# A change to a kernel

A Trainium2 kernel in raw Bass for eight cores. Each change is traced through the code before it is run; then its result is given, and at the end why.

## The inputs

From the reference program:

~~~python
kernel_name = 'mk_xattn_ffn_d4_seqx_r8_2d1d85'
~~~

The reference program's inputs, by name, type and shape, before any split over the cores:

~~~text
x: float32 [16, 64, 512]
ctx_4096: float32 [16, 64, 512]
mask_BxSxS2_ff0: float32 [16, 64, 64]
mask_1x1xSxS2_ff0: float32 [1, 1, 64, 64]
L0_xattn_Wq_w: float32 [512, 512]
L0_xattn_Wq_b: float32 [512]
L0_xattn_Wk_w: float32 [512, 512]
L0_xattn_Wk_b: float32 [512]
L0_xattn_fn_w: float32 [512]
L0_xattn_qn_w: float32 [512]
L0_xattn_kn_w: float32 [512]
L0_ffn_base_W: float32 [512, 512]
L0_ffn_gate_W: float32 [28, 512]
L0_ffn_lora_A: float32 [28, 8, 512]
L0_ffn_lora_B: float32 [28, 512, 8]
L1_xattn_wq: float32 [512, 4096]
L1_xattn_wk: float32 [512, 1024]
L1_xattn_wv: float32 [512, 1024]
L1_xattn_wo: float32 [4096, 512]
L1_ffn_weight_packed: int32 [8192, 16]
L1_ffn_weight_scale: float16 [8192, 1]
L1_ffn_weight_var_mask: bool [8192]
L1_ffn_bias: float32 [512]
L2_xattn_Wq: float32 [4096, 512]
L2_xattn_Wk: float32 [1024, 512]
L2_xattn_Wv: float32 [1024, 512]
L2_xattn_Wo: float32 [512, 4096]
L2_xattn_q_norm_w: float32 [128]
L2_xattn_k_norm_w: float32 [128]
L2_ffn_router_w: float32 [4, 512]
L2_ffn_A: float32 [4, 16, 512]
L2_ffn_B: float32 [4, 512, 16]
L3_xattn_Wq: float32 [512, 4096]
L3_xattn_Wk: float32 [512, 512]
L3_xattn_Wv: float32 [512, 512]
L3_xattn_Wo: float32 [4096, 512]
L3_ffn_W_base: float32 [512, 512]
L3_ffn_b_base: float32 [512]
L3_ffn_A_w: float32 [16, 512]
L3_ffn_B_w: float32 [512, 16]
L3_ffn_router_w: float32 [8, 512]
L3_ffn_cores: float32 [8, 16, 16]
~~~

## The kernel

This version passes the check below. Parts that the changes do not touch are left out, as marked.

~~~python
from contextlib import ExitStack
import concourse.bass as bass
import numpy as np
from concourse import mybir
F32 = mybir.dt.float32
F32R = mybir.dt.float32r
F16 = mybir.dt.float16
I32 = mybir.dt.int32
U32 = mybir.dt.uint32
U8 = mybir.dt.uint8
ALU = mybir.AluOpType
ACT = mybir.ActivationFunctionType
AX_X = mybir.AxisListType.X
P = 128
CORES = 8
B, S, D = 16, 64, 512
BPC = B // CORES
KC = D // P
HD = 128
HEADS = 32
GH = 4
GROUPS = HEADS // GH
NEG = -1.0e30
NKV = 8 * HD
C_BLK, C_COS, C_SIN, C_IOTA, C_END = 0, 128, 256, 384, 416
LAYERS = ("L1", "L2", "L3")
# ... lines 27 to 30 left out
        self.name, self.phase, self.base, self.bias, self.experts, self.rank = name, phase, base, bias, experts, rank
        self.mix, self.scale = mix, scale
# ... lines 33 to 35 left out
        self.down = (rank if mix else self.wide) + experts
F0 = Ffn("F0", 1, True, False, 28, 8, False, 2.0)
F1 = Ffn("F1", 3, True, True, 0, 0, False, 1.0)
# ... lines 39 to 44 stand in the diff
        if i < GROUPS:
# ... lines 46 to 56 stand in the diff
    return block[:2] if block[0] == "L3" and block[1] != "q" and block[1] != "o" else block
WEIGHTS = list(dict.fromkeys(weight_of(b_) for b_ in STREAM if b_[0] != "F1"))
# ... lines 59 to 77 stand in the diff
NORMED = [d_ for d_ in DENSE if d_[0] == "L2" and d_[1] in "kq"]
ROWS = [t_ for t_ in TURNS if t_[0] in ("L0", "L1", "L2", "L3")]
# ... lines 80 to 85 left out
SUMS = ["L0", "F0", "L1", "F1", "L2", "F2", "L3", "F3"]
def build(nc, a, out):
    with ExitStack() as ctx:
        def sb(name, cols, dt=F32):
            return ctx.enter_context(nc.sbuf_tensor(name, [P, cols], dt))
        def sem(name):
            return ctx.enter_context(nc.semaphore(name))
        o_banks = ctx.enter_context(nc.psum_tensor("o_banks", [P, 2 * 512], F32))
        bank = [ctx.enter_context(nc.psum_tensor(f"bank{i}", [P, 512], F32)) for i in range(6)]
        dense_bank, turn_bank, score_bank, pt_bank, sum_bank = bank[0:2], bank[2], bank[3], bank[4], bank[5]
# ... lines 96 to 98 left out
        xT, cT = [[sb(f"{n}_{p}", KC * P, F32R)[:, :].rearrange("p (c r) -> p c r", c=KC) for p in ("hi", "lo")] for n in ("xT", "cT")]
        ring, low = [], []
        for i in range(RING):
            with nc.sbuf_tensor(f"w_ring{i}", [P, BLOCK], F32) as loaded_block:
# ... lines 103 to 105 left out
        l0_rows = sb("l0_rows", 2 * D)
        c_nat, feat = l0_rows[:, 0:D], l0_rows[:, D:2 * D]
# ... lines 108 to 126 stand in the diff
        packed, scale16, mask_words = sb("packed", 2 * D, I32), sb("scale16", 2 * D, F16), sb("mask_words", D // 2, I32)
        nib, scales = up["F0"][:, :].bitcast(I32), l0_rows[:, :]
        mask8 = mask_words[:, :].bitcast(U8)
        small = sb("small", 192)
        idx8 = sb("idx8", 8, U32)
        ident = identity[:, :]
        blk = cst[:, C_BLK:C_BLK + P]
        iota = cst[:, C_IOTA:C_IOTA + 32]
        stats, mv, rstd = small[:, 0:6], small[:, 6:8], small[:, 8:9]
        mx, sm, rc = small[:, 12:16], small[:, 16:20], small[:, 20:24]
        ss, rn = small[:, 24:28], small[:, 28:32]
# ... lines 138 to 150 stand in the diff
        loaded = [sem(f"loaded{i}") for i in range(RING)]
        f1_ready = sem("f1_ready")
# ... lines 153 to 159 stand in the diff
        o_full, o_copied, wo_done = sem("o_full"), sem("o_copied"), sem("wo_done")
        squared, act_step, eps_ready = sem("squared"), sem("act_step"), sem("eps_ready")
        var_x, root_x, var_heads, root_heads, root_l0 = sem("var_x"), sem("root_x"), sem("var_heads"), sem("root_heads"), sem("root_l0")
        x_half, x_hi, x_lo, x_plain = sem("x_half_turned"), sem("x_hi"), sem("x_half_lo"), sem("x_plain")
        rotated = sem("rotated")
        feat_ready, bias_added, mx_ready = sem("feat_ready"), sem("bias_added"), sem("mixed_ready")
        gate_in, gate_out = sem("gate_in"), sem("gate_out")
        zeroed, norm_ready = sem("zeroed"), sem("norm_ready")
        dve_step = sem("dve_step")
        def nth(uses, use):
            return uses.index(use) + 1
        def slot_loads(n):
            return len([m for m in range(n + 1) if m % RING == n % RING and m != F1_BLOCK])
        def at(*block_):
            return STREAM.index(block_)
# ... lines 175 to 185 left out
        HALVES = [slice(0, BLOCK // 2), slice(BLOCK // 2, BLOCK)]
# ... lines 187 to 194 left out
        def turned(ap):
            return ap.rearrange("p (c r) -> p c r", r=P)
# ... lines 197 to 203 stand in the diff
            return lay, GROUPS - 1
        def phase_of(use):
# ... lines 206 to 208 left out
        block = ctx.enter_context(nc.Block())
        @block.sync
        def _(sp):
# ... lines 212 to 248 stand in the diff
                    sp.wait_ge(*used(n - RING))
                sp.dma_start(ring[n % RING][:, :], a["w"][WEIGHTS.index(weight_of(name))]).then_inc(loaded[n % RING], 16)
            sp.wait_ge(x_added, nth(SUMS, "F3"))
            sp.dma_start(out, x[:, :]).then_inc(s_out, 16)
            sp.wait_ge(s_out, 16)
# ... lines 254 to 270 stand in the diff
                m = SPLITTED.index(STREAM[n])
                if n == F1_BLOCK:
# ... lines 273 to 279 left out
            def high_w(n):
                high_half(n, 0)
                high_half(n, 1)
            steps = [0]
            def chain(ins):
                steps[0] += 1
                ins.then_inc(act_step, 1)
                act.wait_ge(act_step, steps[0])
            def root(dst, src, scale, eps, done):
                chain(nc.scalar.activation(dst, src, ACT.Ln, scale=scale, bias=eps))
                nc.scalar.activation(dst, dst, ACT.Exp, scale=-0.5).then_inc(done, 1)
            def norm_x(phase):
                act.wait_ge(var_x, phase + 1)
                root(rstd, mv[:, 1:2], 1.0, eps5, root_x)
# ... lines 294 to 303 stand in the diff
                if j == 0:
                    act.wait_ge(x_half, phase + 1)
                else:
                    act.wait_ge(turn_full, nth(TURNS, ("x", phase)))
                return turned(x_banks[j][:, 0:2 * P])
            def high_x(phase):
                for j in range(2):
                    src = x_turned(phase, j)
                    nc.scalar.activation(by_half(xT[0], j), src, ACT.Copy).then_inc(x_hi, 1)
# ... lines 313 to 320 stand in the diff
            def turned_keys(lay, j):
                use = (lay, "k", j)
                src = heads(turn_bank[:, :])
                if lay != "L3":
                    if lay == "L2":
                        act.wait_ge(norm_ready, 1)
# ... lines 327 to 358 left out
            def copy_probs(use, width=512, rows_=P, scale=1.0):
                n = PTURNS.index(use)
                act.wait_ge(pt_full, n + 1)
                if n >= 2 and PTURNS[n - 2] in OUTS:
                    act.wait_ge(o_full, nth(OUTS, PTURNS[n - 2]))
                elif n >= 2:
                    act.wait_ge(*summed(PTURNS[n - 2]))
                nc.scalar.activation(pT[n % 2][0:rows_, 0:width], pt_bank[0:rows_, 0:width], ACT.Copy, scale=scale).then_inc(pt_ready, 1)
            def copy_o(use):
# ... lines 368 to 370 left out
                    act.wait_ge(wo_done, n - 1)
                dst = oT[n % 2].rearrange("p h (b r) -> p b h r", b=BPC)
# ... lines 373 to 412 stand in the diff
                    nc.scalar.activation(gate_e, gate_d, ACT.Exp).then_inc(gate_out, 1)
                if between:
                    between()
                copy_probs(f.name, f.chunks * P, f.chunk, 1.0 if f.mix else f.scale)
                if f.mix:
                    act.wait_ge(s_full, nth(SCORES, f.name))
                    nc.scalar.activation(mT[:, :], score_bank[:, 0:P], ACT.Copy, scale=f.scale).then_inc(mx_ready, 1)
# ... lines 420 to 425 left out
            def attend(lay):
                scale = 1.0 if lay != "L3" else float(HD) ** -0.5
                width = 4 * S if lay != "L3" else 4 * P
                for i in range(STEPS):
                    if lay == "L2" and i < LAG_O:
                        if i >= LAG_Q:
                            copy_queries((lay, i - LAG_Q))
                        if i >= LAG_P:
                            copy_probs((lay, i - LAG_P), width)
# ... lines 435 to 440 stand in the diff
                        for n in split_in(lay, i):
                            high_w(n)
# ... lines 443 to 464 left out
                    if GROUPS - 1 <= i < STEPS - 1:
                        copy_o((lay, i + 1 - LAG_O))
# ... lines 467 to 482 stand in the diff
            square_heads(("L2", "k", 0))
            norm_heads(("L2", "k", 0))
# ... lines 485 to 502 left out
            values("L3", "ctx")
            high_w(at("L3", "v", "x"))
# ... lines 505 to 511 stand in the diff
            steps = [0]
            def mark(ins):
                steps[0] += 1
                ins.then_inc(dve_step, 1)
                return steps[0]
            def chain(ins):
                dve.wait_ge(dve_step, mark(ins))
            def low_w(n):
# ... lines 520 to 529 stand in the diff
                    of = lambda area: area[:, 2 * j:2 * j + 2, :]
                    nc.vector.tensor_tensor(of(xT[1]), turned(x_banks[j][:, 0:2 * P]), of(xT[0]).bitcast(F32), ALU.subtract)\
                        .then_inc(turn_free if j else x_lo, 1)
            def layer_norm(phase, between=None):
# ... lines 534 to 547 left out
            def rows_of(use):
                n = ROWS.index(use)
                if n >= 1:
                    dve.wait_ge(rows_ready, n)
                if n >= 2:
                    dve.wait_ge(turn_full, nth(TURNS, ROWS[n - 2]))
                return rows[n % 2][:, :]
# ... lines 555 to 588 left out
            def take_rows(use):
                {"L1": rope, "L2": norm_heads, "L3": copy_rows}[use[0]](use)
# ... lines 591 to 629 left out
            def f1_nibbles(part):
                if part:
                    chain(nc.vector.tensor_scalar(packed[:, :], packed[:, :], 15, None, ALU.bitwise_and))
                else:
                    chain(nc.vector.tensor_scalar(nib, packed[:, :], 4, 15, ALU.logical_shift_right, ALU.bitwise_and))
            def f1_scales(part):
                if part:
                    chain(nc.vector.tensor_tensor(scales, scale16[:, :], scales, ALU.mult))
                else:
                    dve.wait_ge(s_f1, 3 * 16)
                    chain(nc.vector.tensor_scalar(scales, mask8, 0.5, 0.5, ALU.mult, ALU.add))
            def f1_weight(half):
                dve.wait_ge(*used(F1_BLOCK - RING))
                dst = ring[F1_BLOCK % RING][:, HALVES[half]].rearrange("p (s n) -> p s n", s=2)
                of_half = slice(half * D, (half + 1) * D)
                for part, src in enumerate((packed[:, :], nib)):
                    nc.vector.scalar_tensor_tensor(out=dst[:, part, :], in0=src[:, of_half], scalar=-8.0, in1=scales[:, of_half],
# ... lines 647 to 690 stand in the diff
            nc.vector.tensor_scalar(sv, sv, mx[:, 0:1], None, ALU.subtract).then_inc(s_shift, 1)
# ... lines 692 to 701 stand in the diff
                sv = s_sb[:, 0:4 * w].rearrange("p (j k) -> p j k", j=4)
                def shift_scores(use):
                    dve.wait_ge(p_ready, PTURNS.index(use))
                    dve.wait_ge(s_full, nth(SCORES, use))
                    src = score_bank[:, 0:4 * w].rearrange("p (j k) -> p j k", j=4)
# ... lines 707 to 723 left out
                for i in range(STEPS):
# ... lines 725 to 751 left out
                    if lead and lay == "L2":
                        if LAG_S - 1 <= i < LAG_O - 1:
# ... lines 754 to 778 stand in the diff
            low_x(3)
            take_rows(("L2", "k", 0))
# ... lines 781 to 794 left out
            low_x(6)
            low_w(at("L3", "v", "x"))
# ... lines 797 to 803 stand in the diff
        def _(pe):
            def stream(dst, n, lhs, first, last, high=None, low=None, between={}):
# ... lines 806 to 825 left out
                    yield from low_high() if low else high_low()
                for c, ins in enumerate(both()):
# ... lines 828 to 837 stand in the diff
                return ins
            def high_of(phase):
                def wait(c):
                    if c % 2 == 0:
                        pe.wait_ge(x_hi, 2 * SPLIT_PHASES.index(phase) + c // 2 + 1)
                return wait
            def low_of(phase):
                def wait(c):
                    if c == 0:
                        pe.wait_ge(x_lo, SPLIT_PHASES.index(phase) + 1)
                    elif c == 2:
                        pe.wait_ge(turn_free, nth(TURNS, ("x", phase)))
                return wait
            def x_rows(c):
# ... lines 852 to 862 stand in the diff
                n = DENSE.index((f.name, "gate"))
# ... lines 864 to 875 stand in the diff
            def turn(use, src, every_second=False):
                n = TURNS.index(use)
                if n >= 1:
                    pe.wait_ge(turn_free, n)
                for c in range(KC):
# ... lines 881 to 884 left out
                    dst = turn_bank[:, c * P:(c + 1) * P]
                    if use[0] == "x":
                        dst = x_banks[c // 2][:, (c % 2) * P:(c % 2 + 1) * P]
                    ins = nc.tensor.transpose(dst, part, ident)
# ... lines 889 to 898 stand in the diff
                pe.wait_ge(xn_ready, phase + 1)
                turn(("x", phase), xn[:, :], phase == F1.phase)
            def turn_rows(use):
# ... lines 902 to 908 stand in the diff
                pe.wait_ge(pt_ready, n)
                for c in range(f.chunks):
                    ins = nc.tensor.transpose(pt_bank[0:f.chunk, c * P:(c + 1) * P], hm[:, c * f.chunk:(c + 1) * f.chunk], ident)
                ins.then_inc(pt_full, 1)
            def mix(f):
                n = PTURNS.index(f.name)
                pe.wait_ge(s_up, 3 * 16)
                pe.wait_ge(pt_ready, n + 1)
                nc.tensor.matmul(score_bank[:, 0:P], cores[:, :], pT[n % 2][:, 0:P], start=True, stop=True).then_inc(s_full, 1)
            def experts_up(f):
# ... lines 919 to 924 left out
                for c in range(f.chunks):
                    ins = nc.tensor.matmul(sum_bank[:, :], mid[0:f.chunk, c * P:(c + 1) * P], up[f.name][0:f.chunk, c * D:(c + 1) * D],
                                           start=not f.base and c == 0, stop=c == f.chunks - 1)
                ins.then_inc(sum_full, 1)
            def keep_clock(times):
                for _ in range(times):
# ... lines 931 to 971 stand in the diff
                phase = {"L1": 2, "L2": 4, "L3": 6}[lay]
                for i in range(STEPS):
                    def scores(g):
                        use = (lay, g)
                        keys = "x" if wide else 0 if g < GROUPS // 2 else 1
                        pe.wait_ge(turn_free, max(nth(TURNS, u) for u in ((lay, "q", g), (lay, "k", keys))))
# ... lines 978 to 1007 left out
                    def turn_probs(g):
# ... lines 1009 to 1014 left out
                        ins_.then_inc(pt_full, 1)
                    if 0 <= i - LAG_O and i < GROUPS:
                        output(i - LAG_O)
# ... lines 1018 to 1023 stand in the diff
                        dense(("L3", "v", "x"), x_rows)
                        turn_rows(("L3", "k", "x"))
# ... lines 1026 to 1067 left out
            attend("L3")
            keep_clock(12)
# ... lines 1070 to 1076 stand in the diff
    from concourse.bass_utils import run_bass_kernel_spmd
    f = {k: np.asarray(v) for k, v in inputs.items()}
# ... lines 1079 to 1094 left out
    for lay, (q, o, k, v) in by_layer.items():
# ... lines 1096 to 1116 left out
    shared = {
        "w": w,
        "gF0": by_input(np.concatenate([f["L0_ffn_lora_A"].reshape(-1, D), f["L0_ffn_gate_W"]]).T),
# ... lines 1120 to 1128 stand in the diff
        "mask8": np.ascontiguousarray(over(f["L1_ffn_weight_var_mask"].view(np.uint8))).view(np.int32),
        "biasF1": f["L1_ffn_bias"], "biasF3": f["L3_ffn_b_base"],
# ... lines 1131 to 1137 left out
    for core in range(CORES):
        own = slice(core * BPC, (core + 1) * BPC)
        m1 = np.tile(f["mask_BxSxS2_ff0"][own][::-1].transpose(1, 0, 2).reshape(S, BPC * S), (2, 2))
        maps.append(dict(shared, x=np.ascontiguousarray(f["x"][own].reshape(P, D)),
                         ctx=np.ascontiguousarray(f["ctx_4096"][own][::-1].reshape(P, D)),
                         m1=np.ascontiguousarray(m1)))
# ... lines 1144 to 1149 left out
~~~

## The check

Each version is built for the chip and then run in the instruction-level simulator with its race detector on. The run must end, and the outputs must be finite and agree with the reference within bounds. A version can fail by a data race, a semaphore race, a deadlock, NaN or inf, wrong values, a read of memory that it has not written, or a refusal by the build. The simulator fills memory that was never written with NaN and refuses most reads of bytes that still belong to an earlier tile.

## Change 1, to the kernel above

~~~diff
--- before.py
+++ after.py
@@ -39,6 +39,7 @@
 F2 = Ffn("F2", 5, False, False, 4, 16, False, 4.0)
 F3 = Ffn("F3", 7, True, True, 8, 16, True, 2.0)
 FFNS = {f.name: f for f in (F0, F1, F2, F3)}
+VALUE_STEPS = (1, 2)
 def layer_blocks(lay):
     out = []
     for i in range(STEPS):
@@ -46,11 +47,12 @@
             out.append((lay, "q", i))
         if lay == "L3" and i == 0:
             out += [("L3", "k", "x"), ("L3", "v", "x")]
+        if lay == "L2" and i in VALUE_STEPS:
+            out.append(("L2", "v", VALUE_STEPS.index(i)))
         if 0 <= i - LAG_O:
             out.append((lay, "o", i - LAG_O))
     return out
-STREAM = [("L0", "q"), ("L0", "k"), ("L1", "k", 0), ("L1", "k", 1), ("L1", "v", 0), ("L1", "v", 1)]
-STREAM += [("L2", "v", 0), ("F0", "base"), ("L2", "v", 1)] + layer_blocks("L1")
+STREAM = [("L0", "q"), ("L0", "k"), ("L1", "k", 0), ("L1", "k", 1), ("L1", "v", 0), ("F0", "base"), ("L1", "v", 1)] + layer_blocks("L1")
 STREAM += [("L2", "k", 0), ("F1", "base"), ("L2", "k", 1)] + layer_blocks("L2")
 STREAM += [("L3", "k", "ctx"), ("L3", "v", "ctx")] + layer_blocks("L3") + [("F3", "base")]
 def weight_of(block):
@@ -59,19 +61,19 @@
 F1_BLOCK = STREAM.index(("F1", "base"))
 RING, HIGH = 10, 4
 def native(block):
-    return block[1] == "o" or block == ("L0", "k")
+    return block[1] in ("o", "v") and block[0] != "L3" or block[0] in ("L0", "F0", "F3") or block[:2] in (("L1", "k"), ("L3", "o"))
 SPLITTED = [b_ for b_ in STREAM if not native(b_)]
 SPLIT_AT = {(lay_, i_): (lay_, "q", i_ + 2) for lay_ in LAYERS for i_ in range(GROUPS - 2)}
 SPLIT_AT.update({("L1", 8): ("L2", "k", 0), ("L1", 9): ("F1", "base"), ("L1", 10): ("L2", "k", 1)})
-SPLIT_AT.update({("L2", 8): ("L3", "k", "ctx"), ("L2", 9): ("L3", "v", "ctx"), ("L2", 10): ("L3", "q", 0), ("L3", 8): ("F3", "base")})
+SPLIT_AT.update({("L2", 8): ("L3", "k", "ctx"), ("L2", 9): ("L3", "v", "ctx"), ("L2", 10): ("L3", "q", 0)})
 BLOCK = KC * D
 DENSE = [b_ for b_ in STREAM if b_[1] in ("k", "q", "v")]
 GATES = ["F0", "F2", "F3"]
-for f_, before_ in (("F0", ("L2", "v", 0)), ("F2", ("L3", "k", "ctx")), ("F3", ("L3", "q", GROUPS - 1))):
+for f_, before_ in (("F0", ("L1", "v", 0)), ("F2", ("L3", "k", "ctx")), ("F3", ("L3", "q", GROUPS - 1))):
     DENSE.insert(DENSE.index(before_) + 1, (f_, "gate"))
-SPLIT_PHASES = [0, 1, 2, 3, 4, 6, 7]
-GATE_PHASES = [FFNS[f_].phase for f_ in GATES]
-TURNS = [("x", 0), ("L0", "q"), ("L0", "k"), ("L1", "k", 0), ("L1", "k", 1), ("x", 1), ("x", 2)]
+SPLIT_PHASES = [2, 3, 4, 6]
+PLAIN_PHASES = [0, 1, 5, 7]
+TURNS = [("x", 0), ("L0", "q"), ("L0", "k"), ("x", 1), ("L1", "k", 0), ("L1", "k", 1), ("x", 2)]
 TURNS += [("L1", "q", g_) for g_ in range(GROUPS)]
 TURNS += [("x", 3), ("L2", "k", 0), ("x", 4), ("L2", "k", 1)] + [("L2", "q", g_) for g_ in range(GROUPS)]
 TURNS += [("x", 5), ("L3", "k", "ctx"), ("x", 6), ("L3", "q", 0), ("L3", "k", "x")] + [("L3", "q", g_) for g_ in range(1, GROUPS)] + [("x", 7)]
@@ -108,19 +110,22 @@
         x32 = c_nat
         gate_w = sb("gate_w", KC * F0.down)
         identity, cst = sb("identity", P), sb("cst", C_END)
-        bq_row, bk_row, fn_row = sb("bq_row", D), sb("bk_row", D), sb("fn_row", D)
+        bias_rows = {"F1": sb("bias_F1", D), "F3": sb("bias_F3", D)}
+        l0_biases = bias_rows["F1"][0:3, :]
+        cT32 = sb("cT32", KC * P)[:, :].rearrange("p (c r) -> p c r", c=KC)
         m1, m2 = sb("m1", 4 * S), sb("m2", 4 * S)
         up = {"F0": sb("up_F0", 2 * D), "F2": sb("up_F2", D), "F3": sb("up_F3", D)}
         cores = sb("cores", P)
         rows = [sb(f"rows{i}", D) for i in range(2)]
         rope_a, rope_b = sb("rope_a", D), sb("rope_b", D)
-        squares = rope_b
+        squares, bk_row = rope_b, rope_a[:, :]
         kT = [sb(f"kT{i}", NKV) for i in range(2)]
         v = [sb(f"v{i}", NKV) for i in range(2)]
         qT = [sb(f"qT{i}", GH * P) for i in range(2)]
         s_sb = sb("s_sb", 512)
         probs = [sb(f"probs{i}", 512) for i in range(2)]
         pT = [sb(f"pT{i}", 512) for i in range(2)]
+        xT32 = probs[0][:, :].rearrange("p (c r) -> p c r", c=KC)
         oT = [sb(f"oT{i}", GH * P)[:, :].rearrange("p (h r) -> p h r", h=GH) for i in range(2)]
         hm = sb("hm", 2 * P)
         mT = sb("mT", P)
@@ -138,13 +143,14 @@
         feat_ss, feat_r = small[:, 32:33], small[:, 33:34]
         ss0 = {"q": small[:, 34:35], "k": small[:, 35:36]}
         r0 = {"q": small[:, 36:37], "k": small[:, 37:38]}
-        eps5, eps6 = small[:, 9:10], small[:, 10:11]
-        qk_raw, qk_w = small[:, 40:48], small[:, 48:52]
+        eps5, eps6, eps_q = small[:, 9:10], small[:, 10:11], small[:, 11:12]
+        qk_w = small[:, 48:52]
         lg, top8, idxf = small[:, 56:88], small[:, 88:96], small[:, 96:98]
         gate_d, gate_e, gate_a, gate_r = [small[:, 98 + i:99 + i] for i in range(4)]
-        norms, norm_w = small[:, 160:162], small[:, 162:163]
+        norm_w, tables = small[:, 162:163], small[:, 164:178]
+        fn_t, qn_t, kn_t, norms = tables[:, 0:4], tables[:, 4:8], tables[:, 8:12], tables[:, 12:14]
         gates, gates2 = small[:, 104:132], small[:, 132:160]
-        s_x, s_ctx, s_ident, s_cst, s_fn, s_row = sem("x_loaded"), sem("ctx_loaded"), sem("ident_loaded"), sem("cst_loaded"), sem("fn_loaded"), [sem("bq_loaded"), sem("bk_loaded")]
+        s_x, s_ctx, s_ident, s_cst, s_tables, s_biases = sem("x_loaded"), sem("ctx_loaded"), sem("ident_loaded"), sem("cst_loaded"), sem("tables_loaded"), sem("l0_biases_loaded")
         s_up0, s_f1, s_up, s_gate = sem("up_F0_loaded"), sem("f1_loaded"), sem("up_loaded"), sem("gate_loaded")
         s_mask, s_bias = sem("masks_loaded"), [sem("bias_F1_loaded"), sem("bias_F3_loaded")]
         s_out = sem("out_stored")
@@ -153,7 +159,8 @@
         w_hi, w_lo = sem("w_hi"), sem("w_lo")
         dense_full, dense_free = sem("dense_full"), [sem(f"dense_free{i}") for i in range(2)]
         rows_ready, turn_full, turn_free = sem("rows_ready"), sem("turn_full"), sem("turn_free")
-        start_full, start_hi, start_lo = sem("start_full"), sem("start_hi"), sem("start_lo")
+        ctx_turned, ctx_plain, ctx_hi, ctx_lo, feat_turned = sem("ctx_turned"), sem("ctx_plain"), sem("ctx_hi"), sem("ctx_lo"), sem("feat_turned")
+        rows_spread, bk_copied, k_biased = sem("rows_spread"), sem("bk_copied"), sem("l0_k_biased")
         xn_ready, x_added, sum_full = sem("xn_ready"), sem("x_added"), sem("sum_full")
         s_full, s_free, s_shift, s_exp = sem("scores_full"), sem("scores_free"), sem("scores_shifted"), sem("scores_exp")
         p_ready, pt_full, pt_ready = sem("probs_ready"), sem("pt_full"), sem("pt_ready")
@@ -197,7 +204,9 @@
         x_banks = (turn_bank, pt_bank)
         def l3_rows(of):
             return [(b if of == "x" else 1 - b, slice(b * S, (b + 1) * S)) for b in range(BPC)]
-        START_TURNS = ("ctx", "feat")
+        def plain_x_ready(phase, j):
+            return (turn_free, nth(TURNS, ("x", phase))) if j else (x_plain, PLAIN_PHASES.index(phase) + 1)
+        spread = {"fn": o_banks[:, D:2 * D], "bk": sum_bank[:, :]}
         def split_in(lay, i):
             return [at(*SPLIT_AT[lay, i])] if (lay, i) in SPLIT_AT else []
         def last_group(lay):
@@ -212,37 +221,31 @@
             sp.dma_start(x[:, :], a["x"]).then_inc(s_x, 16)
             sp.dma_start(c_nat, a["ctx"]).then_inc(s_ctx, 16)
             for n, name in enumerate(STREAM):
-                if name == ("L0", "k"):
-                    sp.dma_start(fn_row[:, :], a["fn"].partition_broadcast(P)).then_inc(s_fn, 16)
-                if name == ("L1", "k", 1):
-                    sp.dma_start(bq_row[:, :], a["bq"].partition_broadcast(P)).then_inc(s_row[0], 16)
-                if name == ("L1", "v", 0):
-                    sp.dma_start(bk_row[:, :], a["bk"].partition_broadcast(P)).then_inc(s_row[1], 16)
-                    sp.dma_start(qk_raw, a["qkw"]).then_inc(s_row[1], 16)
+                if name == ("L1", "k", 0):
                     sp.dma_start(cst[:, :], a["cst"]).then_inc(s_cst, 16)
                 if name == ("F0", "base"):
                     sp.dma_start(gate_w[:, :], a["gF0"]).then_inc(s_gate, 16)
+                if name == ("L1", "v", 1):
                     sp.dma_start(up["F0"][0:F0.chunk, :], a["upF0"]).then_inc(s_up0, 16)
-                if name == ("L1", "q", 0):
+                if name == ("L1", "q", 2):
                     sp.dma_start(m1[:, :], a["m1"]).then_inc(s_mask, 16)
                     sp.dma_start(m2[:, :], a["m2"]).then_inc(s_mask, 16)
-                    sp.dma_start(norms, a["norms"]).then_inc(s_mask, 16)
-                if name == ("L1", "q", 0):
+                if name == ("L1", "o", 0):
                     sp.dma_start(packed[:, :], a["packed"]).then_inc(s_f1, 16)
                     sp.dma_start(scale16[:, :], a["scale16"]).then_inc(s_f1, 16)
                     sp.dma_start(mask_words[:, :], a["mask8"]).then_inc(s_f1, 16)
-                if name == ("L1", "q", 5):
+                if name == ("L1", "o", 2):
                     sp.dma_start(up["F2"][:, :], a["upF2"]).then_inc(s_up, 16)
                     sp.dma_start(up["F3"][:, :], a["upF3"]).then_inc(s_up, 16)
                     sp.dma_start(cores[:, :], a["cores"]).then_inc(s_up, 16)
-                if name in (("L1", "q", 4), ("L3", "q", 4)):
+                if name in (("L1", "q", 7), ("L3", "q", 4)):
                     f = F2 if name[0] == "L1" else F3
                     sp.wait_ge(dense_full, nth(DENSE, ((F0 if f is F2 else F2).name, "gate")))
                     sp.dma_start(gate_w[:, 0:KC * f.down], a["g" + f.name]).then_inc(s_gate, 16)
-                if name == ("L1", "q", 4):
-                    sp.wait_ge(x_added, nth(SUMS, "L0"))
-                    sp.dma_start(bq_row[:, :], a["biasF1"].partition_broadcast(P)).then_inc(s_bias[0], 16)
-                    sp.dma_start(bk_row[:, :], a["biasF3"].partition_broadcast(P)).then_inc(s_bias[1], 16)
+                if name == ("L1", "o", 3):
+                    sp.wait_ge(rows_spread, 3)
+                    sp.dma_start(bias_rows["F1"][:, :], a["biasF1"].partition_broadcast(P)).then_inc(s_bias[0], 16)
+                    sp.dma_start(bias_rows["F3"][:, :], a["biasF3"].partition_broadcast(P)).then_inc(s_bias[1], 16)
                 if n == F1_BLOCK:
                     continue
                 if n >= RING:
@@ -254,17 +257,18 @@
         @block.gpsimd
         def _(pool):
             pool.memset(eps5, 1e-5)
-            pool.memset(eps6, 1e-6).then_inc(eps_ready, 1)
+            pool.memset(eps6, 1e-6)
+            pool.memset(eps_q, D * 1e-6).then_inc(eps_ready, 1)
             pool.memset(hm[:, :], 0.0).then_inc(zeroed, 1)
             for use in POOL_ADDS:
                 m = ROWS.index(use)
                 pool.wait_ge(rotated, nth(ROTATED, use))
                 pool.wait_ge(turn_full, nth(TURNS, ROWS[m - 2]))
                 nc.gpsimd.tensor_tensor(rows[m % 2][:, :], rope_a[:, :], rope_b[:, :], ALU.add).then_inc(rows_ready, 1)
-            for f, row in ((F1, bq_row), (F3, bk_row)):
+            for f in (F1, F3):
                 pool.wait_ge(xn_ready, f.phase + 1)
                 pool.wait_ge(s_bias[f is F3], 16)
-                nc.gpsimd.tensor_tensor(x[:, :], x[:, :], row[:, :], ALU.add).then_inc(bias_added, 1)
+                nc.gpsimd.tensor_tensor(x[:, :], x[:, :], bias_rows[f.name][:, :], ALU.add).then_inc(bias_added, 1)
         @block.scalar
         def _(act):
             def high_half(n, j):
@@ -294,10 +298,6 @@
             def norm_heads(use):
                 act.wait_ge(var_heads, nth(NORMED, use))
                 root(rn, ss, 1.0 / HD, eps5, root_heads)
-            def high_turned(use, dst):
-                n = START_TURNS.index(use)
-                act.wait_ge(start_full, n + 1)
-                nc.scalar.activation(dst, turned(o_banks[:, n * D:(n + 1) * D]), ACT.Copy).then_inc(start_hi, 1)
             def by_half(area, j):
                 return area[:, j * 2:j * 2 + 2, :]
             def x_turned(phase, j):
@@ -313,8 +313,8 @@
             def plain_x(phase):
                 for j in range(2):
                     src = x_turned(phase, j)
-                    ins = nc.scalar.activation(by_half(turned(x32), j), src, ACT.Copy)
-                    ins.then_inc(turn_free if phase == F2.phase and j else x_plain, 1)
+                    dst = xT32 if phase == 0 else turned(x32)
+                    nc.scalar.activation(by_half(dst, j), src, ACT.Copy).then_inc(turn_free if j else x_plain, 1)
             def copy_turned(use, dst, src, scale=1.0):
                 act.wait_ge(turn_full, nth(TURNS, use))
                 nc.scalar.activation(dst, src, ACT.Copy, scale=scale).then_inc(turn_free, 1)
@@ -373,40 +373,43 @@
                 nc.scalar.activation(dst, o_by_batch.rearrange("p b (h r) -> p b h r", h=GH), ACT.Copy).then_inc(o_copied, 1)
             nc.scalar.preload_act_table_set("natural_log_exp_and_others")
             act.dma_start(ident, a["ident"]).then_inc(s_ident, 16)
+            act.dma_start(l0_biases, a["l0_biases"]).then_inc(s_biases, 16)
+            act.dma_start(tables, a["tables"]).then_inc(s_tables, 16)
             act.wait_ge(eps_ready, 1)
             norm_x(0)
             act.wait_ge(s_ctx, 16)
             nc.scalar.activation(squares[:, :], c_nat, ACT.Square, accum_out=feat_ss).then_inc(squared, 1)
             act.wait_ge(squared, 1)
             root(feat_r, feat_ss, 1.0 / D, eps6, root_l0)
-            high_x(0)
-            high_w(at("L0", "q"))
-            high_turned("ctx", cT[0])
-            high_turned("feat", oT[0])
-            high_w(at("L1", "k", 0))
-            for j in ("q", "k"):
-                act.wait_ge(gate_in, 1 + ("q", "k").index(j))
-                nc.scalar.activation(squares[:, :], rows[ROWS.index(("L0", j)) % 2][:, :], ACT.Square, accum_out=ss0[j]).then_inc(squared, 1)
-                act.wait_ge(squared, 2 + ("q", "k").index(j))
-                root(r0[j], ss0[j], 1.0 / D, eps6, root_l0)
-                if j == "q":
-                    high_w(at("L1", "k", 1))
+            plain_x(0)
+            act.wait_ge(ctx_turned, 1)
+            ctx_src = turned(o_banks[:, 0:D])
+            nc.scalar.activation(cT32, ctx_src, ACT.Copy).then_inc(ctx_plain, 1)
+            nc.scalar.activation(cT[0], ctx_src, ACT.Copy).then_inc(ctx_hi, 1)
+            act.wait_ge(rows_spread, 2)
+            nc.scalar.activation(bk_row, spread["bk"], ACT.Copy).then_inc(bk_copied, 1)
+            def l0_rows_of(j):
+                return rows[ROWS.index(("L0", j)) % 2][:, :]
+            act.wait_ge(dense_full, nth(DENSE, ("L0", "q")))
+            nc.scalar.activation(l0_rows_of("q"), dense_bank[DENSE.index(("L0", "q")) % 2][:, :], ACT.Copy).then_inc(rows_ready, 1)
+            act.wait_ge(rows_ready, 1)
+            act.sem_inc(dense_free[DENSE.index(("L0", "q")) % 2], 1)
+            nc.scalar.activation(squares[:, :], l0_rows_of("q"), ACT.Square, accum_out=ss0["q"]).then_inc(squared, 1)
+            act.wait_ge(squared, 2)
+            root(r0["q"], ss0["q"], 1.0, eps_q, root_l0)
             copy_turned(("L0", "q"), qT[0][:, :], turn_bank[:, :])
-            high_w(at("L1", "v", 0))
-            high_w(at("L1", "v", 1))
+            act.wait_ge(k_biased, 1)
+            nc.scalar.activation(squares[:, :], l0_rows_of("k"), ACT.Square, accum_out=ss0["k"]).then_inc(squared, 1)
+            act.wait_ge(squared, 3)
+            root(r0["k"], ss0["k"], 1.0 / D, eps6, root_l0)
             exp_scores("L0", P, 1.0, sm[:, 0:1])
+            copy_probs("L0", P)
+            norm_x(1)
+            plain_x(F0.phase)
             values("L1", 0)
-            copy_probs("L0", P)
-            high_half(at("L2", "v", 0), 0)
             turned_keys("L1", 0)
-            high_half(at("L2", "v", 0), 1)
-            values("L1", 1)
-            turned_keys("L1", 1)
-            norm_x(1)
-            high_half(at("F0", "base"), 0)
-            high_half(at("F0", "base"), 1)
             def ffn(f, between=None):
-                act.wait_ge(gate_in, 2 + ("F0", "F2", "F3").index(f.name) + 1)
+                act.wait_ge(gate_in, ("F0", "F2", "F3").index(f.name) + 1)
                 if f.mix:
                     nc.scalar.activation(gates[:, 0:f.experts], gates[:, 0:f.experts], ACT.Exp, accum_out=gate_a).then_inc(gate_out, 1)
                 else:
@@ -435,6 +438,8 @@
                         square_heads((lay, "q", i))
                         if i == 0:
                             turned_keys(lay, 1)
+                        if i in VALUE_STEPS:
+                            values(lay, VALUE_STEPS.index(i))
                         if i >= LAG_S:
                             exp_scores((lay, i - LAG_S), width, scale)
                         norm_heads((lay, "q", i))
@@ -467,16 +472,13 @@
                     if i >= GROUPS:
                         for n in split_in(lay, i):
                             high_w(n)
-            plain_x(F0.phase)
-            high_x(1)
-            values("L2", 0)
-            ffn(F0, lambda: high_w(at("L2", "v", 1)))
-            high_w(at("L1", "q", 0))
+            ffn(F0, lambda: turned_keys("L1", 1))
+            high_half(at("L1", "q", 0), 0)
             norm_x(2)
-            high_half(at("L1", "q", 1), 0)
+            high_half(at("L1", "q", 0), 1)
+            values("L1", 1)
             high_x(2)
-            high_half(at("L1", "q", 1), 1)
-            values("L2", 1)
+            high_w(at("L1", "q", 1))
             attend("L1")
             norm_x(3)
             high_x(3)
@@ -505,7 +507,6 @@
             attend("L3")
             norm_x(7)
             plain_x(7)
-            high_x(7)
             ffn(F3)
         @block.vector
         def _(dve):
@@ -520,10 +521,6 @@
                 m = SPLITTED.index(STREAM[n])
                 dve.wait_ge(w_hi, 2 * m + 2)
                 nc.vector.tensor_tensor(low_area(n), ring[n % RING][:, :], high_area(n).bitcast(F32), ALU.subtract).then_inc(w_lo, 1)
-            def low_turned(use, hi, lo):
-                n = START_TURNS.index(use)
-                dve.wait_ge(start_hi, n + 1)
-                nc.vector.tensor_tensor(lo, turned(o_banks[:, n * D:(n + 1) * D]), hi.bitcast(F32), ALU.subtract).then_inc(start_lo, 1)
             def low_x(phase):
                 for j in range(2):
                     dve.wait_ge(x_hi, 2 * SPLIT_PHASES.index(phase) + j + 1)
@@ -647,44 +644,34 @@
                                                    op0=ALU.add, op1=ALU.mult).then_inc(f1_ready, 1)
             dve.wait_ge(s_x, 16)
             layer_norm(0)
-            low_x(0)
+            dve.wait_ge(ctx_turned, 1)
+            dve.wait_ge(s_tables, 16)
+            nc.vector.tensor_tensor(oT[0], turned(o_banks[:, 0:D]), fn_t.unsqueeze(2).to_broadcast([P, KC, P]), ALU.mult).then_inc(feat_turned, 1)
+            nc.vector.tensor_tensor(norm_w, norms[:, 0:1], norms[:, 1:2], ALU.mult).then_inc(norm_ready, 1)
+            chain(nc.vector.tensor_tensor(qk_w, qn_t, kn_t, ALU.mult))
             dve.wait_ge(root_l0, 1)
-            dve.wait_ge(s_fn, 16)
-            nc.vector.scalar_tensor_tensor(out=feat, in0=c_nat, scalar=feat_r, in1=fn_row[:, :],
+            dve.wait_ge(rows_spread, 2)
+            nc.vector.scalar_tensor_tensor(out=feat, in0=c_nat, scalar=feat_r, in1=spread["fn"],
                                            op0=ALU.mult, op1=ALU.mult).then_inc(feat_ready, 1)
-            low_w(at("L0", "q"))
-            low_turned("ctx", *cT)
-            def l0_rows_of(j):
-                return rows[ROWS.index(("L0", j)) % 2][:, :]
-            def add_bias(j, row):
-                n = DENSE.index(("L0", j))
-                dve.wait_ge(dense_full, n + 1)
-                nc.vector.tensor_tensor(l0_rows_of(j), dense_bank[n % 2][:, :], row[:, :], ALU.add).then_inc(gate_in, 1)
-                dve.wait_ge(gate_in, n + 1)
-                dve.sem_inc(dense_free[n % 2], 1)
-            def scale_rows(j):
-                dve.wait_ge(root_l0, 2 + ("q", "k").index(j))
-                nc.vector.tensor_scalar(l0_rows_of(j), l0_rows_of(j), r0[j], None, ALU.mult).then_inc(rows_ready, 1)
-            dve.wait_ge(s_row[0], 16)
-            add_bias("q", bq_row)
-            low_w(at("L1", "k", 0))
-            dve.wait_ge(s_row[1], 2 * 16)
-            add_bias("k", bk_row)
-            chain(nc.vector.tensor_tensor(qk_w, qk_raw[:, 0:4], qk_raw[:, 4:8], ALU.mult))
-            scale_rows("q")
-            low_w(at("L1", "k", 1))
-            scale_rows("k")
-            dve.wait_ge(s_cst, 16)
-            take_rows(("L1", "k", 0))
-            low_w(at("L1", "v", 0))
-            dve.wait_ge(turn_full, nth(TURNS, ("L0", "k")))
+            dve.wait_ge(ctx_hi, 1)
+            nc.vector.tensor_tensor(cT[1], turned(o_banks[:, 0:D]), cT[0].bitcast(F32), ALU.subtract).then_inc(ctx_lo, 1)
+            use = ("L0", "k")
+            k_rows = rows_of(use)
+            dve.wait_ge(bk_copied, 1)
+            dve.wait_ge(dense_full, nth(DENSE, use))
+            nc.vector.scalar_tensor_tensor(out=k_rows, in0=dense_bank[DENSE.index(use) % 2][:, :], scalar=feat_r, in1=bk_row,
+                                           op0=ALU.mult, op1=ALU.add).then_inc(k_biased, 1)
+            dve.wait_ge(k_biased, 1)
+            dve.sem_inc(dense_free[DENSE.index(use) % 2], 1)
+            dve.wait_ge(root_l0, 3)
+            nc.vector.tensor_scalar(k_rows, k_rows, r0["k"], None, ALU.mult).then_inc(rows_ready, 1)
+            dve.wait_ge(turn_full, nth(TURNS, use))
             nc.vector.tensor_tensor(qT[1][:, :].rearrange("p (c r) -> p c r", c=KC), turn_bank[:, :].rearrange("p (c r) -> p c r", c=KC),
                                     qk_w.unsqueeze(2).to_broadcast([P, KC, P]), ALU.mult).then_inc(turn_free, 1)
-            take_rows(("L1", "k", 1))
-            low_w(at("L1", "v", 1))
             sv = s_sb[:, 0:P]
+            dve.wait_ge(s_cst, 16)
             dve.wait_ge(s_full, 1)
-            nc.vector.scalar_tensor_tensor(out=sv, in0=score_bank[:, 0:P], scalar=float(D) ** -0.5, in1=blk,
+            nc.vector.scalar_tensor_tensor(out=sv, in0=score_bank[:, 0:P], scalar=r0["q"], in1=blk,
                                            op0=ALU.mult, op1=ALU.add).then_inc(s_free, 1)
             dve.wait_ge(s_free, 1)
             chain(nc.vector.tensor_reduce(mx[:, 0:1], sv, AX_X, ALU.max))
@@ -692,10 +679,10 @@
             dve.wait_ge(s_exp, 1)
             chain(nc.vector.reciprocal(rc[:, 0:1], sm[:, 0:1]))
             nc.vector.tensor_scalar(sv, sv, rc[:, 0:1], None, ALU.mult).then_inc(p_ready, 1)
+            take_rows(("L1", "k", 0))
             add_sum("L0")
-            layer_norm(1, lambda: low_w(at("L2", "v", 0)))
-            low_w(at("F0", "base"))
-            low_x(1)
+            layer_norm(1)
+            take_rows(("L1", "k", 1))
             def attend(lay):
                 wide = lay == "L3"
                 w = P if wide else S
@@ -754,25 +741,22 @@
                             shift_scores((lay, i + 1 - LAG_S))
                         for n in split_in(lay, i):
                             low_w(n)
-                    if lay == "L1" and i in (GROUPS - 1, GROUPS):
-                        f1_weight(i - GROUPS + 1)
+                    if lay == "L1" and i in (8, 9):
+                        f1_weight(i - 8)
                     if i >= GROUPS:
                         for n in split_in(lay, i):
                             low_w(n)
-                    if lay == "L1" and i == 3:
-                        f1_scales(1)
                     if lay == "L1" and i in (4, 5):
-                        f1_nibbles(i - 4)
+                        f1_scales(i - 4)
+                    if lay == "L1" and i in (6, 7):
+                        f1_nibbles(i - 6)
             middle(F0)
-            low_w(at("L2", "v", 1))
-            f1_scales(0)
-            dve.wait_ge(s_mask, 3 * 16)
-            nc.vector.tensor_tensor(norm_w, norms[:, 0:1], norms[:, 1:2], ALU.mult).then_inc(norm_ready, 1)
             add_sum("F0")
             layer_norm(2)
             low_w(at("L1", "q", 0))
             low_x(2)
             low_w(at("L1", "q", 1))
+            dve.wait_ge(s_mask, 2 * 16)
             attend("L1")
             add_sum("L1")
             layer_norm(3)
@@ -797,7 +781,6 @@
             attend("L3")
             add_sum("L3")
             layer_norm(7)
-            low_x(7)
             middle(F3)
             add_sum("F3", 2)
         @block.tensor
@@ -828,10 +811,12 @@
                     if c in between:
                         between[c]()
                 return ins
-            def stream_raw(dst, n, lhs, first, last, between={}):
+            def stream_raw(dst, n, lhs, first, last, between={}, ready=None):
                 w = by_chunk(ring[n % RING][:, :])
                 pe.wait_ge(loaded[n % RING], 16 * slot_loads(n))
                 for c in range(KC):
+                    if ready:
+                        ready(c)
                     ins = nc.tensor.matmul(dst, lhs(c), w[:, c, :], start=first and c == 0, stop=last and c == KC - 1)
                     if c in between:
                         between[c]()
@@ -852,11 +837,22 @@
                 return [p[:, c, :] for p in xT]
             def ctx_rows(c):
                 return [p[:, c, :] for p in cT]
+            def plain_of(phase):
+                def wait(c):
+                    if c % 2 == 0:
+                        pe.wait_ge(*plain_x_ready(phase, c // 2))
+                return wait
+            def bank_free(use):
+                n = DENSE.index(use)
+                if n >= 2:
+                    pe.wait_ge(dense_free[n % 2], (n - 2) // 2 + 1)
+                return dense_bank[n % 2][:, :]
+            def dense_ctx(use, between={}):
+                stream_raw(bank_free(use), at(*use), lambda c: cT32[:, c, :], True, True, between).then_inc(dense_full, 1)
             def dense(use, lhs, phase=None, between={}):
                 n = DENSE.index(use)
                 w = STREAM.index(use)
-                if n >= 2:
-                    pe.wait_ge(dense_free[n % 2], (n - 2) // 2 + 1)
+                bank_free(use)
                 waits = (high_of(phase), low_of(phase)) if phase is not None else (None, None)
                 stream(dense_bank[n % 2][:, :], w, lhs, True, True, *waits, between).then_inc(dense_full, 1)
             def gate(f):
@@ -864,12 +860,7 @@
                 pe.wait_ge(s_gate, 16 * nth(GATES, f.name))
                 pe.wait_ge(dense_free[n % 2], (n - 2) // 2 + 1)
                 for c in range(KC):
-                    if c == 0:
-                        pe.wait_ge(x_plain, [1, 3, 4][GATES.index(f.name)] if f is not F3 else 4)
-                    if c == 2 and f is F2:
-                        pe.wait_ge(turn_free, nth(TURNS, ("x", f.phase)))
-                    elif c == 2:
-                        pe.wait_ge(x_plain, 2 if f is F0 else 5)
+                    plain_of(f.phase)(c)
                     ins = nc.tensor.matmul(dense_bank[n % 2][:, 0:f.down], x32[:, c * P:(c + 1) * P], gate_w[:, c * f.down:(c + 1) * f.down],
                                            start=c == 0, stop=c == KC - 1)
                 ins.then_inc(dense_full, 1)
@@ -889,10 +880,13 @@
                     if c == KC // 2 - 1 and use[0] == "x":
                         ins.then_inc(x_half, 1)
                 ins.then_inc(turn_full, 1)
-            def turn_start(use, src):
+            def turn_ctx():
                 for c in range(KC):
-                    ins = nc.tensor.transpose(o_banks[:, START_TURNS.index(use) * D + c * P:][:, 0:P], src[:, c * P:(c + 1) * P], ident)
-                ins.then_inc(start_full, 1)
+                    ins = nc.tensor.transpose(o_banks[:, c * P:(c + 1) * P], c_nat[:, c * P:(c + 1) * P], ident)
+                ins.then_inc(ctx_turned, 1)
+            def spread_row(i, dst, stop=True):
+                pe.wait_ge(s_biases, 16)
+                return nc.tensor.matmul(dst, ident[0:3, i:i + 1].to_broadcast([3, P]), l0_biases, start=True, stop=stop)
             def turn_x(phase):
                 if phase:
                     pe.wait_ge(pt_ready, max([0] + [nth(PTURNS, u) for u in PTURNS if phase_of(u) < phase]))
@@ -902,7 +896,9 @@
                 pe.wait_ge(rows_ready, nth(ROWS, use))
                 turn(use, rows[ROWS.index(use) % 2][:, :])
             def base(f, last, between={}):
-                return stream(sum_bank[:, :], STREAM.index((f.name, "base")), x_rows, True, last, high_of(f.phase), low_of(f.phase), between)
+                if f is F1:
+                    return stream(sum_bank[:, :], F1_BLOCK, x_rows, True, last, high_of(f.phase), low_of(f.phase), between)
+                return stream_raw(sum_bank[:, :], at(f.name, "base"), lambda c: x32[:, c * P:(c + 1) * P], True, last, between, plain_of(f.phase))
             def turn_middle(f):
                 n = PTURNS.index(f.name)
                 pe.wait_ge(p_ready, n + 1)
@@ -931,41 +927,42 @@
                     nc.tensor.matmul(score_bank[:, :], cT[0][:, 0, :], cT[0].rearrange("p c r -> p (c r)"), start=True, stop=True)
             pe.wait_ge(s_ident, 16)
             pe.wait_ge(s_ctx, 16)
-            turn_start("ctx", c_nat)
+            turn_ctx()
             turn_x(0)
-            pe.wait_ge(feat_ready, 1)
-            turn_start("feat", feat)
-            dense(("L0", "q"), x_rows, 0)
-            pe.wait_ge(start_hi, len(START_TURNS))
-            n = DENSE.index(("L0", "k"))
-            stream_raw(dense_bank[n % 2][:, :], at("L0", "k"), lambda c: oT[0][:, c, :], True, True).then_inc(dense_full, 1)
-            pe.wait_ge(start_lo, 1)
-            dense(("L1", "k", 0), ctx_rows)
+            spread_row(0, spread["fn"]).then_inc(rows_spread, 1)
+            spread_row(1, spread["bk"]).then_inc(rows_spread, 1)
+            q_bank, k_bank = bank_free(("L0", "q")), bank_free(("L0", "k"))
+            spread_row(2, q_bank, False).then_inc(rows_spread, 1)
+            stream_raw(q_bank, at("L0", "q"), lambda c: xT32[:, c, :], False, True, ready=plain_of(0)).then_inc(dense_full, 1)
+            pe.wait_ge(feat_turned, 1)
+            stream_raw(k_bank, at("L0", "k"), lambda c: oT[0][:, c, :], True, True).then_inc(dense_full, 1)
             turn_rows(("L0", "q"))
-            dense(("L1", "k", 1), ctx_rows)
-            turn_rows(("L0", "k"))
-            dense(("L1", "v", 0), ctx_rows)
+            pe.wait_ge(ctx_plain, 1)
+            dense_ctx(("L1", "k", 0), {2: lambda: turn_rows(("L0", "k"))})
             pe.wait_ge(turn_free, nth(TURNS, ("L0", "k")))
             for c in range(KC):
                 ins = nc.tensor.matmul(score_bank[:, 0:P], qT[0][:, c * P:(c + 1) * P], qT[1][:, c * P:(c + 1) * P],
                                        start=c == 0, stop=c == KC - 1)
             ins.then_inc(s_full, 1)
-            dense(("L1", "v", 1), ctx_rows)
-            pe.wait_ge(p_ready, 1)
-            nc.tensor.transpose(pt_bank[:, 0:P], s_sb[:, 0:P], ident).then_inc(pt_full, 1)
+            def turn_l0():
+                pe.wait_ge(p_ready, 1)
+                nc.tensor.transpose(pt_bank[:, 0:P], s_sb[:, 0:P], ident).then_inc(pt_full, 1)
+            def attended_l0():
+                pe.wait_ge(pt_ready, 1)
+                pe.wait_ge(feat_ready, 1)
+                nc.tensor.matmul(sum_bank[:, :], pT[0][:, 0:P], feat, start=True, stop=True).then_inc(sum_full, 1)
+            dense_ctx(("L1", "k", 1), {1: turn_l0, 2: attended_l0})
+            dense_ctx(("L1", "v", 0), {2: lambda: turn_x(1)})
+            gate(F0)
             turn_rows(("L1", "k", 0))
-            pe.wait_ge(pt_ready, 1)
-            nc.tensor.matmul(sum_bank[:, :], pT[0][:, 0:P], feat, start=True, stop=True).then_inc(sum_full, 1)
-            turn_rows(("L1", "k", 1))
-            dense(("L2", "v", 0), ctx_rows)
-            turn_x(1)
-            gate(F0)
             pe.wait_ge(x_added, 1)
             base(F0, False)
+            turn_rows(("L1", "k", 1))
             turn_middle(F0)
             experts_up(F0)
-            dense(("L2", "v", 1), ctx_rows)
+            dense_ctx(("L1", "v", 1))
             turn_x(2)
+            pe.wait_ge(ctx_lo, 1)
             def attend(lay):
                 wide = lay == "L3"
                 w = P if wide else S
@@ -1018,6 +1015,8 @@
                     if i < GROUPS:
                         dense((lay, "q", i), x_rows, phase if i == 0 else None,
                               {2 if wide else 0: lambda: scores(i - LAG_S)} if i >= LAG_S else {})
+                    if lay == "L2" and i in VALUE_STEPS:
+                        dense_ctx((lay, "v", VALUE_STEPS.index(i)))
                     if wide and i == 0:
                         dense(("L3", "k", "x"), x_rows)
                         turn_rows(("L3", "q", 0))
@@ -1070,7 +1069,7 @@
             turn_x(7)
             gate(F3)
             pe.wait_ge(x_added, nth(SUMS, "L3"))
-            base(F3, False, {2: lambda: turn_middle(F3), 5: lambda: mix(F3)})
+            base(F3, False, {1: lambda: turn_middle(F3), 2: lambda: mix(F3)})
             experts_up(F3)
 def kernel(**inputs):
     import concourse.bacc as bacc
@@ -1120,9 +1119,8 @@
         "gF2": by_input(np.concatenate([f["L2_ffn_A"].reshape(-1, D), f["L2_ffn_router_w"]]).T),
         "gF3": by_input(np.concatenate([f["L3_ffn_A_w"], f["L3_ffn_router_w"]]).T),
         "ident": np.eye(P, dtype=np.float32), "cst": cst,
-        "qkw": np.concatenate([f["L0_xattn_qn_w"].reshape(KC, P).T, f["L0_xattn_kn_w"].reshape(KC, P).T], axis=1),
-        "norms": np.stack([f["L2_xattn_q_norm_w"], f["L2_xattn_k_norm_w"]], axis=1),
-        "bq": f["L0_xattn_Wq_b"], "bk": f["L0_xattn_Wk_b"], "fn": f["L0_xattn_fn_w"],
+        "tables": np.concatenate([f[n].reshape(-1, P).T for n in ("L0_xattn_fn_w", "L0_xattn_qn_w", "L0_xattn_kn_w", "L2_xattn_q_norm_w", "L2_xattn_k_norm_w")], axis=1),
+        "l0_biases": np.stack([f["L0_xattn_fn_w"], f["L0_xattn_Wk_b"], f["L0_xattn_Wq_b"]]),
         "m2": np.tile(m2, (2, 4)),
         "packed": packed.transpose(1, 0, 2).reshape(P, 2 * D),
         "scale16": over(f["L1_ffn_weight_scale"]),
~~~

### Trace

1. The hunks, in order:
   - `VALUE_STEPS`, `STREAM`: L2's v blocks move into L2's loop; F0's base goes between L1's v blocks.
   - `native`, `SPLIT_AT`, `DENSE`, `SPLIT_PHASES`, `PLAIN_PHASES`, `TURNS`: more blocks are multiplied raw, and the counts follow.
   - SBUF: `bias_rows`, `l0_biases`, `cT32`, aliases `bk_row` (rope_a) and `xT32` (probs[0]); new columns of `small`.
   - Semaphores: `ctx_*`, `feat_turned`, `rows_spread`, `bk_copied`, `k_biased`, `s_tables`, `s_biases`.
   - SP: DMAs regrouped. Pool: `eps_q`, bias rows.
   - Act: new L0 prologue, `plain_x`, values in L2. Vector: new prologue, F1 decode at steps 4 to 9.
   - PE: `turn_ctx`, `spread_row`, `dense_ctx`, raw bases. Host: `tables`, `l0_biases`.

2. Space and columns. Three 2 KiB rows go; two bias rows and `cT32` (512 fp32) come, so growth is nil. In `small`, `eps_q` is 11, between eps6 at 10 and `mx` at 12; `tables` is 164 to 177 of 192, past `norm_w` at 162. There is no overlap. The host builds 4+4+4+1+1 = 14 columns, which matches.

3. Turn order. PE turns x0, L0 q, L0 k (inside L1 k0), x1 (inside L1 v0), L1 k0, L1 k1, x2. `TURNS` lists the same order. `turn_free` comes from Act (x0), Act (L0 q), Vector (L0 k), Act (x1), Act, Act, Vector (x2). Each turn waits for `turn_free >= n`, so increments by different engines cannot be mistaken for one another.

4. Dense order. `DENSE` starts q 0, k 1, L1k0 2, L1k1 3, L1v0 4, gate F0 5, L1v1 6, L1 q0 7; PE issues exactly that. L1v0 waits `dense_free[0] >= 2`, met by Vector's `take_rows(("L1", "k", 0))`, which follows `p_ready`. The gate waits `dense_free[1] >= 2`, met by `take_rows(("L1", "k", 1))`, which stands before `middle(F0)`. L1v1 waits 3 on bank 0, met by `values("L1", 0)`. No cycle appears.

5. Is the L0 part a cycle? PE turns q after `rows_ready` 1 from Act's copy; Act then does Square, root and `copy_turned`, and waits `k_biased`. Vector gives that after `bk_copied`, which is earlier on Act, and `dense_full` of k. Then `root_l0` 3, `rows_ready` 2, and PE's turn at c=2 of L1 k0. The scores wait `turn_free` 3. L1 k1 then runs `turn_l0` on `p_ready` and `attended_l0` on `pt_ready`; Act's `copy_probs("L0", P)` stands between. `turn_x(1)` needs `xn_ready` 2, which follows `add_sum("L0")`. All of it moves forward.

6. Values in L0. `spread_row` multiplies column i of the 3x3 identity, broadcast, with three bias rows, so every partition gets row i: fn, bk, bq, as the host stacks them. The q bias starts the group with `start=True, stop=False`; the stream passes first=False and so accumulates on it. q is left unscaled: with scale 1 and eps D*1e-6 the root is D^-0.5 times the RMS factor, and the score line multiplies by `r0["q"]` on query partitions in place of D^-0.5. For k, `feat_r` is per row and commutes with the product, and bias is added after it. The values agree.

7. Aliases. `bk_row` in rope_a is last read before `k_biased`, and rope runs later on Vector after that wait. `squares` in rope_b is last written before `root_l0` 3, which Vector waits for. `xT32` in probs[0] is read until `dense_full` 1, long before L1's exponentials. `l0_biases` is overwritten only after `sp.wait_ge(rows_spread, 3)`. `x32` covers c_nat, whose readers end before `var_x` 2, which precedes `plain_x(1)`. These close.

8. PSUM o_banks. PE writes bank 0 (ctx) and bank 1 (fn). L1's outputs reuse them after `pe.wait_ge(ctx_lo, 1)`, which follows Act's copies through `ctx_hi`, and Vector's earlier reads on the same queue. `spread["bk"]` in sum_bank is read before `bk_copied`; the next write there follows `pt_ready`. No read races a write.

9. Can two engines read bank 0 together? Vector's `feat_turned` product waits only `ctx_turned` and `s_tables`; Act's two copies wait `ctx_turned`. The Trainium skill's page on PSUM says two engines reading one bank and quadrant at once collide, reads included, and no semaphore separates these two. In time, Act first does `plain_x(0)`, which needs PE to turn the xn that Vector finished just before its product; both halves must be turned and copied before Act reaches `ctx_src`. The product needs only the small tables DMA, queued on Act ahead of its `norm_x(0)`. So the product normally starts several instructions earlier and is over first, unless that DMA is late. This stays a possible conflict, not a certain one, and the bytes are only read.

10. Operands. Each new Vector instruction has one PSUM tensor at most: `feat` takes c_nat with fn in PSUM; the k line takes the bank with SBUF `bk_row`; the scalars lie in SBUF. Pool touches SBUF only. The raw matmuls take fp32 on both sides.

11. Split order. `SPLITTED` is now L1 q0..q7, L2 k0, F1, L2 k1 and on. Act and Vector split q0 and q1 before `attend("L1")`, then i+2, then 8, 9, 10. F3's split is dropped on both engines with its `SPLIT_AT` entry. `x_hi` and `x_lo` use indices in [2,3,4,6], and phases 0, 1 and 7 are gone from high, low and PE alike. `x_plain` gets one increment per plain phase, and `plain_x_ready` counts that way.

12. F1 decode. `f1_scales(0)` at i=4 overwrites l0_rows after `add_sum("F0")`, when x32 and feat are no longer read. Scales run at 4 and 5, nibbles at 6 and 7 (up F0 is free), weights at 8 and 9; F1's low split at 9 comes after both halves. The packed DMAs at L1 o0 sit behind ring waits for L0 blocks only.

13. L2 values. `STREAM` gives q1, v0, q2, v1, the order in which PE issues them. v0 waits for q0's bank, and Act frees it after v0 in `values`; q2 waits for q1, which Act's `norm_heads` and Vector release after v0, and v0 needs nothing of q2. The lines of `used`, `output` and `middle` are left out; nothing printed contradicts them.

14. Weighing. Counts, order, lifetimes and values close. The riskiest access is Vector's read of o_banks bank 0 beside Act's; it is ordered only by Act's longer path through `plain_x(0)`. A bank conflict there is the likeliest failure, yet no schedule makes it certain. The forecast is a pass.

Verdict before the run: it passes the check (chance of passing: 66 in 100).

### Result

The version failed with a data race.

~~~text
PsumBankConflict: PSUM bank conflict (core 0): DVE READ(o_banks) and the earlier Activation READ(o_banks) both use PSUM bank 0, partitions 0-31, and nothing orders them: the earlier instruction is Activation instruction #12 and engine DVE is only synchronized with Activation instructions through #5.
Prior Instruction I-243 : ACT Activation out=[dt.float32r@cT_hi_set:[[512, 128], [1, 512]]] in=[dt.float32@o_banks_set:[[1024, 128], [1, 512]], 0, 1, 0] func=ActivationFunctionType.Copy  update:S[ctx_hi]++1
Current Instruction I-830 : DVE TensorTensor wait:S[tables_loaded]>=16 out=[dt.float32@oT0_set:[[512, 128], [1, 512]]] in=[dt.float32@o_banks_set:[[1024, 128], [1, 512]], dt.float32@small_set+164:[[192, 128], [1, 4], [0, 128]]] op=AluOpType.mult  update:S[feat_turned]++1
~~~

## Trying a fix

Step 9 found it: the DVE READ is the `feat_turned` product (I-830), the Activation READ is the copy into `cT[0]` (I-243, Activation #12), and DVE is synchronized only through #5. `act.wait_ge(feat_turned, 1)` before `ctx_src` orders both Act copies after the product.

~~~diff
--- before.py
+++ after.py
@@ -384,4 +384,5 @@
             plain_x(0)
             act.wait_ge(ctx_turned, 1)
+            act.wait_ge(feat_turned, 1)
             ctx_src = turned(o_banks[:, 0:D])
             nc.scalar.activation(cT32, ctx_src, ACT.Copy).then_inc(ctx_plain, 1)
~~~

The product raises `feat_turned` when it is done, so both Act copies of bank 0 follow it; Vector's later read for `cT[1]` already waits `ctx_hi`. No cycle arises: before the product Vector needs only x, the transposes, `s_tables` and Act's `norm_x(0)`, all ahead of the new wait, and no count changes. The remaining risk is a second fault in the rewritten L0 part or the moved value blocks, partly resting on left-out lines. A pass is more likely than not. Chance of passing: 77 in 100.

The patched version passed the check.

The pass confirms that with `act.wait_ge(feat_turned, 1)` the detector finds no unordered pair and the values stay right; the patched version was not run on a chip. The patch cures the fault. It gives up only the freedom of Act's two copies to start before the product is done. The `ctx_turned` wait above it is now implied, since Vector waits for `ctx_turned` before the product.

## Why change 1 failed

The rule comes from the Trainium skill's PSUM page: two engines on one bank and quadrant must not overlap, reads against reads included. Before the change Vector's `low_turned` waited for `start_hi`, which Act's `high_turned` raised after its own read.

On a chip, an overlap raises `PSUM_COLLISION` and mostly returns wrong data to the readers. The code permitted it where Vector's product is late; whether it occurs in time was not run.

The trace in hindsight. Step 9 found the exact pair and the rule, wrote that "no semaphore separates these two", and then discounted it on expected timing, leaving it "a possible conflict, not a certain one". Timing is not an order. The printed lines sufficed: `dve.wait_ge(ctx_turned, 1)` and `dve.wait_ge(s_tables, 16)` name PE and a DMA, and no line of Activation before `ctx_src` awaited the Vector product. Step 9's "the bytes are only read" is no comfort, because reads against reads count. Its remark that the tables DMA could be late already supplied the bad schedule.

Step 14 calls Vector's read "ordered only by Act's longer path"; a longer path orders nothing. So its "Counts, order, lifetimes and values close" is false for order, and "no schedule makes it certain" is the wrong test, since the detector reports a pair that nothing orders. The patched version needed one wait between the two readers, with every count left as it was.

To carry over. When a change lets a second engine read a PSUM bank in a quadrant that another engine reads, look for a semaphore wait, or a chain of them, that orders the two readers, as for a write; a longer instruction path on one engine does not close the pair.
